# A change to a kernel

A Trainium2 kernel in raw Bass. Each change is traced through the code before it is run; then its result is given, and at the end why.

## The inputs

From the reference program:

~~~python
kernel_name = 'mk_decoder_preln_d1_seqx_r2_8773e6'
~~~

The reference program's inputs, by name, type and shape:

~~~text
x: float32 [8, 100, 512]
ctx_1024: float32 [8, 722, 512]
mask_SxS2_ik0: int32 [100, 722]
L0_attn_Wg: float32 [512, 512]
L0_attn_bg: float32 [512]
L0_attn_Wv: float32 [512, 512]
L0_attn_bv: float32 [512]
L0_attn_Wd: float32 [512, 512]
L0_attn_bd: float32 [512]
L0_xattn_Wq: float32 [512, 512]
L0_xattn_Wk: float32 [512, 512]
L0_xattn_Wv: float32 [512, 512]
L0_ffn_w_gate: float32 [2048, 512]
L0_ffn_w_up: float32 [2048, 512]
L0_ffn_w_down: float32 [512, 2048]
~~~

## The kernel

This version passes the check below. Parts that the changes do not touch are left out, as marked.

~~~python
from contextlib import ExitStack
import concourse.bass as bass
from concourse import mybir
ALU = mybir.AluOpType
ACT = mybir.ActivationFunctionType
AX = mybir.AxisListType
F32 = mybir.dt.float32
BF16 = mybir.dt.bfloat16
I16 = mybir.dt.int16
I32 = mybir.dt.int32
U8 = mybir.dt.uint8
F32R = mybir.dt.float32r
RADD = bass.bass_isa.ReduceOp.add
P = 128
# ... lines 15 to 17 left out
def decoder_layer(nc, x, ctx_rows, ctx_cols, mask, WgT, bg, WvT, bv, WdT, bd, Wq, Wk, WxvT,
                  w_gateT, w_upT, w_downT, out):
    B, S, D = x.shape
    T = ctx_rows.shape[1]
    I = w_gateT.shape[1]
    KD = D // P
    KI = I // P
    HB = B // 2
    HC = HB * S
    TT = (T + P - 1) // P
    TR = T - (TT - 1) * P
    TH = T // 2
    NC = I // 512
    QC = I * D // P // 2048
# ... lines 32 to 41 stand in the diff
            return ctx.enter_context(nc.sbuf_tensor(name, shape, dt))
        def sem(name):
            return ctx.enter_context(nc.semaphore(name))
        w_gate = sb("w_gate", [P, KD, I], BF16)
        w_up = sb("w_up", [P, KD, I], BF16)
        w_down = sb("w_down", [P, KI, D], BF16)
        x1 = sb("x1", [P, B, D], F32)
# ... lines 49 to 51 left out
        bias = sb("bias", [P, 3, KD], F32)
        wsum = sb("wsum", [P, 3, QC], F32)
# ... lines 54 to 69 left out
        hm4 = col[0:S, 20:20 + NC]
# ... lines 71 to 107 left out
        w_q = r_qk.at("w_q", [P, KD, D], F32)
        w_k = r_qk.at("w_k", [P, KD, D], F32)
# ... lines 110 to 128 left out
        wx_raw = r_qk.at("wx_raw", [P, KD, D], F32)
        wx_lo = r_qk.at("wx_lo", [P, KD, D], F32R, over=r_qk.start)
        wx_hi = r_qk.at("wx_hi", [P, KD, D], F32R)
# ... lines 132 to 165 left out
        res = [r_raw.at(f"res{i}", [P, D], F32) for i in range(2)]
        psS = ctx.enter_context(nc.psum_tensor("psS", [P, 2, 512], F32))
        bank = [psS[:, 0, :], psS[:, 1, :]]
        bank += [ctx.enter_context(nc.psum_tensor(f"bank{i}", [P, 512], F32))[:, :] for i in range(2, 8)]
        psT, psY = bank[6], bank[7]
        psTb, bank3b = psT.bitcast(BF16), bank[3].bitcast(BF16)
        x_in = [sem(f"x_in{h}") for h in range(2)]
# ... lines 173 to 179 stand in the diff
        ctx_in = [sem(f"ctx_in{i}") for i in range(2)]
        stored = [sem(f"stored{i}") for i in range(2)]
        id_zero = sem("id_zero")
        consts = sem("consts")
        bias_halved = sem("bias_halved")
        mask_ready = sem("mask_ready")
        st_step = sem("st_step")
# ... lines 187 to 192 left out
        hT_ready = sem("hT_ready")
        w_hi_ready = sem("w_hi_ready")
        w_ready = sem("w_ready")
        w_ready_p = sem("w_ready_p")
        m_mm = sem("m_mm")
        m_hi_ready = sem("m_hi_ready")
        m_ready = sem("m_ready")
        wx_hi_ready = sem("wx_hi_ready")
# ... lines 201 to 209 left out
        wabs = sem("wabs")
        wabs_v = sem("wabs_v")
# ... lines 212 to 263 left out
        HQ = NC + 4
# ... lines 265 to 280 left out
        def cols_of(e):
            return slice(e * P, (e + 1) * P)
        def as_f32(t):
            return t.bitcast(F32)
        block = ctx.enter_context(nc.Block())
        @block.sync
        def _(sp):
            def load_x(h):
# ... lines 289 to 300 stand in the diff
            sp.dma_start(raw0[:, :].rearrange("p (k o) -> p k o", k=KD), wT[0]).then_inc(raw_in[0], 16)
            sp.dma_start(mask_raw, mask).then_inc(mask_in, 16)
            for c in range(QC):
                if c == 2:
                    sp.wait_ge(m_mm, KD)
                sp.dma_start(raw_chunk(1, c), wT[1][:, c, :]).then_inc(raw_in[1], 16)
            sp.wait_ge(rounded, QC)
            sp.dma_start(raw0[:, :].rearrange("p (k o) -> p k o", k=KI), wT[2]).then_inc(raw_in[2], 16)
            def of_batch(t, b, what):
                return t[b] if isinstance(b, int) else t[bass.ds(b, 1), :, :].rearrange(f"o {what} -> (o {what.split()[0]}) {what.split()[1]}")
            def load_ctx_cols(b, hf):
                t0, t1 = TW[hf]
                sp.dma_start(ctxT_raw[:, :, t0:t1],
                             of_batch(ctx_cols, b, "d t")[:, t0:t1].rearrange("(k p) t -> p k t", p=P)).then_inc(ctxT_in[hf], 16)
            def load_ctx_rows(b, par):
                full = (TT - 1) * P
                src = of_batch(ctx_rows, b, "t d")
                sp.dma_start(ctx_raw[par][:, 0:TT - 1, :], src[0:full, :].rearrange("(k p) d -> p k d", p=P)).then_inc(ctx_in[par], 16)
                sp.dma_start(ctx_raw[par][0:TR, TT - 1, :], src[full:T, :]).then_inc(ctx_in[par], 16)
            def store(f, par):
                sp.wait_ge(res_ready, f + 1)
                sp.dma_start(of_batch(out, f, "s d"), res[par][0:S, :]).then_inc(stored[par], 16)
            for par in range(2):
                sp.sem_inc(stored[par], 16)
            sp.wait_ge(sru_mm, 6 * KD)
# ... lines 326 to 328 left out
            sp.wait_ge(rounded, 2 * QC)
            sp.dma_start(wx_raw[:, :, :], WxvT.rearrange("(k p) e -> p k e", p=P)).then_inc(xv_in, 16)
            def next_cols(b, hf):
                sp.wait_ge(s_mm[hf], b)
                load_ctx_cols(b, hf)
            def next_rows(b, par):
                sp.wait_ge(pv_mm, b - 1)
# ... lines 336 to 338 left out
            sp.wait_ge(q_mm, 2 * KD)
# ... lines 340 to 346 left out
            with sp.Fori(1, HB - 1) as j:
# ... lines 348 to 355 left out
            for par in range(2):
                sp.wait_ge(stored[par], 16 * (HB + 1))
        @block.gpsimd
        def _(pool):
# ... lines 360 to 367 left out
            def ln_rstd(n, h):
                b0 = h * HB
                pool.wait_ge(mv_ready, (n + 1) * HB)
                pool.tensor_scalar(veps[0:S, b0:b0 + HB], mv[0:S, b0:b0 + HB, 1], LN_EPS, None, ALU.add).then_inc(ve_ready, 1)
                pool.wait_ge(ve_ready, n + 1)
                pool.tensor_tensor(rstd[0:S, b0:b0 + HB], veps[0:S, b0:b0 + HB], minus_half[0:S, 0:HB],
                                   ALU.pow).then_inc(rstd_ready, 1)
# ... lines 375 to 377 left out
            def weights_lo(e):
                for i in range(3):
                    pool.wait_ge(w_hi_ready, 3 * e + i + 1)
                    pool.tensor_tensor(w_lo[:, i, :, cols_of(e)], w_raw[:, i, :, cols_of(e)], as_f32(w_hi[:, i, :, cols_of(e)]),
                                       ALU.subtract).then_inc(w_ready_p, 1)
# ... lines 383 to 387 left out
            def rows_lo(b, par, parts=(0, 1, 2)):
                for n in parts:
                    r, j0, j1 = ROW_PARTS[n]
                    pool.wait_ge(ctx_hi_ready, 3 * b + n + 1)
                    pool.tensor_tensor(ctx_lo[par][0:r, j0:j1, :], ctx_raw[par][0:r, j0:j1, :], as_f32(ctx_hi[0:r, j0:j1, :]),
                                       ALU.subtract).then_inc(ctx_ready, 1)
            def ln3_rstd(f):
                pool.wait_ge(mv3_ready, f + 1)
                pool.tensor_tensor(veps[0:S, 0:1], mv[0:S, 0, 1:2], eps[0:S, :], ALU.add).then_inc(ve3_ready, 1)
# ... lines 397 to 408 stand in the diff
            rows_lo(0, 0)
            cols_lo(1, 0)
            cols_lo(1, 1)
            rows_lo(1, 1)
            ln3_rstd(0)
            cols_lo(2, 0)
            cols_lo(2, 1)
            cols_lo(3, 0)
            def both(b, par):
                ln3_rstd(b - 1)
                rows_lo(b, par)
# ... lines 420 to 425 left out
            rows_lo(B - 2, 0)
            cols_lo(B - 1, 1)
            rows_lo(B - 1, 1, (0,))
            ln3_rstd(B - 2)
            rows_lo(B - 1, 1, (1, 2))
            ln3_rstd(B - 1)
        @block.tensor
        def _(pe):
            pe.wait_ge(consts, 2)
            def mm3(dst, w_hi, w_lo, x_hi, x_lo, start, stop):
                pe.matmul(dst, w_lo, x_hi, start=start, stop=False)
                pe.matmul(dst, w_hi, x_lo, start=False, stop=False)
                return pe.matmul(dst, w_hi, x_hi, start=False, stop=stop)
            def turn_rows(n):
                bk = bank[6 + n % 2]
                pe.wait_ge(h_ready, n + 1)
# ... lines 442 to 460 stand in the diff
                        pe.wait_ge(tanh_ready, 3 * (j - 2) + i + 1)
                    for k in range(KD):
                        mm = mm3(bank[3 * (j % 2) + i][:, 0:HC], w_hi[:, i, k, cols_of(e)], w_lo[:, i, k, cols_of(e)],
                                 hT_hi[h][:, k, :], hT_lo[h][:, k, :], k == 0, k == KD - 1)
                    mm.then_inc(sru_mm, 1)
            def turn_scan(j):
# ... lines 467 to 473 stand in the diff
                for b in range(HB):
                    t = pe.transpose(bk[0:S, cols_of(b)], scanT[:, e, b * S:(b + 1) * S], ident[:, :])
                t.then_inc(scan_turned, 1)
            def q_rows(h, t0, t1):
                if t0 == 0:
                    pe.wait_ge(hT_ready, B + (h + 1) * HB)
                for t in range(t0, t1):
                    if h == 0:
                        pe.wait_ge(tanh_ready, 3 * (2 * KD - 2) + t + 1)
                    elif t == 0:
                        pe.wait_ge(q_ready, KD)
                    for k in range(KD):
# ... lines 486 to 505 stand in the diff
            sru(2 * KD - 1, 0, 1)
            pe.wait_ge(x1_ready, KD + 2)
            turn_rows(B + 1)
            sru(2 * KD - 1, 1, 2)
            pe.wait_ge(hT_ready, B + 1)
            turn_rows(B + 2)
            sru(2 * KD - 1, 2, 3)
            pe.wait_ge(hT_ready, B + 2)
            turn_rows(B + 3)
            turn_scan(2 * KD - 2)
            q_rows(0, 0, 1)
            turn_scan(2 * KD - 1)
            q_rows(0, 1, KD)
            def scores(b, par, hf, k0=0, k1=KD, first=False):
# ... lines 520 to 528 left out
                for k in range(k0, k1):
                    mm = mm3(psS[0:S, hf, 0:t1 - t0], qs_hi[par][:, k, :], qs_lo[par][:, k, :],
                             ctxT_hi[:, k, t0:t1], ctxT_lo[:, k, t0:t1], k == 0, k == KD - 1)
                if k1 == KD:
                    mm.then_inc(s_mm[hf], 1)
# ... lines 534 to 539 left out
            def pv(b, par, first=False):
# ... lines 541 to 543 left out
                for n, (r, j0, j1) in enumerate(ROW_PARTS):
                    pe.wait_ge(ctx_ready, 3 * b + n + 1)
                    for j in range(j0, j1):
                        mm = mm3(psY[0:S, :], PT_hi[0:r, j, :], PT_lo[0:r, j, :], ctx_hi[0:r, j, :], ctx_lo[par][0:r, j, :],
                                 j == 0, j == TT - 1)
                mm.then_inc(pv_mm, 1)
            def turn_y(b):
                pe.wait_ge(ys_ready, b + 1)
                for k in range(KD):
                    t = pe.transpose(psT[:, k * S:(k + 1) * S], ys[0:S, cols_of(k)], ident[0:S, 0:S])
                t.then_inc(y_turned, 1)
            def xv(b):
                pe.wait_ge(yT_ready, b + 1)
                for k in range(KD):
                    mm = mm3(psY[0:S, :], yT_hi[:, k, :], yT_lo[:, k, :], wx_hi[:, k, :], wx_lo[:, k, :], k == 0, k == KD - 1)
                mm.then_inc(xv_mm, 1)
            def turn_q3(f, prev):
# ... lines 561 to 563 left out
                for k in range(KD):
                    t = pe.transpose(psTb[:, k * S:(k + 1) * S], q3b[0:S, cols_of(k)], ident_b[0:S, 0:S])
                t.then_inc(q3_turned, 1)
            def gate_up(f, c, first=False):
                if first and c == 0:
                    pe.wait_ge(tern_ready, 2 * QC)
                if c == 0:
                    pe.wait_ge(h3T_ready, f + 1)
                last = isinstance(f, int) and f == B - 1
                if c >= 2 and not last:
                    pe.wait_ge(hid_ready, NC * f + c - 1)
                if c >= 1 and last:
                    pe.wait_ge(hid_ready, NC * f + c - 2)
                for n, (w, done) in enumerate(((w_gate, gate_mm), (w_up, up_mm))):
                    if c == 1 and n == 1 and not (first or last):
                        pe.wait_ge(res_ready, f)
                    for k in range(KD):
                        mm = pe.matmul(gu_bank(f, c)[n][0:S, :], h3T[:, k, :], w[:, k, c * 512:(c + 1) * 512],
                                       start=(k == 0), stop=(k == KD - 1))
                    mm.then_inc(done, 1)
            def turn_hid(f, half, to):
                pe.wait_ge(hqb_ready, f + 1)
                for i in range(KI // 2):
                    n = half * KI // 2 + i
                    t = pe.transpose(to.bitcast(BF16)[:, i * S:(i + 1) * S], hq[0:S, cols_of(n)], ident_b[0:S, 0:S])
                t.then_inc(hid_turned, 1)
            def down(f, to):
                for i in range(KI):
                    if i % (KI // 2) == 0:
                        pe.wait_ge(hidT_ready, 2 * f + 1 + i // (KI // 2))
                    mm = pe.matmul(to[0:S, :], hidT[:, i, :], w_down[:, i, :], start=(i == 0), stop=(i == KI - 1))
                mm.then_inc(down_mm, 1)
            def both(b, f, par, npar):
# ... lines 597 to 602 left out
                for c in range(NC):
                    gate_up(f, c)
# ... lines 605 to 609 left out
                xv(b)
            for n in (B + HB, B + HB + 1):
                pe.wait_ge(x1_ready, 2 * KD)
                turn_rows(n)
            scores(0, 0, 0, first=True)
            for n in (B + HB + 2, B + HB + 3):
                pe.wait_ge(hT_ready, n - 1)
                turn_rows(n)
# ... lines 618 to 622 left out
            scores(1, 1, 1, 0, KD // 2)
            turn_y(0)
            scores(1, 1, 1, KD // 2, KD)
            pe.wait_ge(wx_ready, 1)
            xv(0)
            turn_p(1)
            pv(1, 1)
# ... lines 630 to 641 stand in the diff
                    b = j * 2 + u
                    both(b, b - 1, u, 1 - u)
            both(B - 2, B - 3, 0, 1)
            b, f = B - 1, B - 2
            turn_p(b)
            turn_hid(f - 1, 1, psT)
            down(f - 1, bank[5])
# ... lines 649 to 652 left out
            gate_up(f, 0)
            xv(b)
            for c in range(1, NC):
                gate_up(f, c)
            turn_q3(b, False)
            for c in range(NC):
                gate_up(b, c)
            pe.wait_ge(hid_ready, NC * b + 2)
# ... lines 661 to 666 left out
        @block.scalar
        def _(act):
            def rows_hi(n):
                h, b = n // HB % 2, n % HB
                act.wait_ge(h_turned, n + 1)
                act.activation(hT_hi[h][:, :, b * S:(b + 1) * S], bank[6 + n % 2][:, 0:KD * S].rearrange("p (k s) -> p k s", k=KD),
                               ACT.Copy).then_inc(hT_hi_ready, 1)
# ... lines 674 to 681 stand in the diff
            def sru_tanh(j, i0=0, i1=3):
                e = j % KD
                if j == 0:
                    act.wait_ge(bias_halved, 2)
                else:
                    act.wait_ge(scan_ready, j)
                for i, (dst, s) in list(enumerate(((tg, 0.5), (tv, 1.0), (td, 0.5))))[i0:i1]:
                    act.wait_ge(sru_mm, 3 * j + i + 1)
                    act.activation(dst[:, :], bank[3 * (j % 2) + i][:, 0:HC], ACT.Tanh,
                                   bias=bias[:, i, e:e + 1], scale=s).then_inc(tanh_ready, 1)
            def weight_abs(m, c):
                if c == 0:
                    act.wait_ge(raw_in[m], 16 if m != 1 else 16 * QC)
                if m == 2 and c == 0:
                    act.wait_ge(rounded, QC + 2)
# ... lines 697 to 713 stand in the diff
                    rows_hi(B)
                for m, c in ABS_AT.get(j, ()):
                    weight_abs(m, c)
            for i in range(3):
                sru_tanh(2 * KD - 1, i, i + 1)
                rows_hi(B + 1 + i)
            def cols_hi(b, hf):
                t0, t1 = TW[hf]
                act.wait_ge(ctxT_in[hf], b * 16 + 16)
                act.activation(ctxT_hi[:, :, t0:t1], ctxT_raw[:, :, t0:t1], ACT.Copy).then_inc(ctxT_hi_ready[hf], 1)
            def ctx_rows_hi(b, par, n, parts=(0, 1, 2)):
                act.wait_ge(ctx_in[par], n * 32 + 32)
                if not (isinstance(b, int) and b == 0):
                    act.wait_ge(pv_mm, b)
                for r, j0, j1 in (ROW_PARTS[i] for i in parts):
                    act.activation(ctx_hi[0:r, j0:j1, :], ctx_raw[par][0:r, j0:j1, :], ACT.Copy).then_inc(ctx_hi_ready, 1)
            def q_copy(h, t):
                act.wait_ge(q_mm, h * KD + t + 1)
                act.activation(qT[:, t, h * HC:(h + 1) * HC], bank[2 * h + t][:, 0:HC], ACT.Copy).then_inc(q_ready, 1)
            def q_hi(b, par, first=False):
                if not first:
                    act.wait_ge(s_mm[1], b - 1)
                act.activation(qs_hi[par][:, :, :], qT[:, :, bass.ds(b * S, S)], ACT.Copy).then_inc(qs_hi_ready, 1)
            def softmax(b, first=False):
                act.wait_ge(nmax_ready, b + 1)
                if not first:
                    act.wait_ge(p_turned, b)
                act.activation(pr[0:S, :], sm[0:S, :], ACT.Exp, bias=nmax, scale=SCALE, accum_out=rsum).then_inc(p_ready, 1)
            def p_hi(b, first=False):
# ... lines 743 to 745 left out
                for j0, n, k in PT_PARTS:
                    c0 = (j0 % 3) * S
                    act.activation(PT_hi[0:n, j0:j0 + k, :], psS[0:n, j0 // 3, c0:c0 + k * S].rearrange("p (k s) -> p k s", k=k),
                                   ACT.Copy).then_inc(PT_hi_ready, 1)
            def scale_y(b, first=False):
# ... lines 751 to 754 left out
                act.activation(ys[0:S, :], psY[0:S, :], ACT.Copy, scale=rinv).then_inc(ys_ready, 1)
            def y_hi(b, first=False):
# ... lines 757 to 759 left out
                act.activation(yT_hi[:, :, :], psT[:, 0:KD * S].rearrange("p (k s) -> p k s", k=KD), ACT.Copy).then_inc(yT_hi_ready, 1)
            def tanh_gate(f, c, par, first=False):
                if c == 0:
                    act.wait_ge(sg_ready, f + 1)
                act.wait_ge(gate_mm, NC * f + c + 1)
                if not (first and c < 2):
                    act.wait_ge(pg_ready, NC * f + c - 1)
                act.activation(tt[c % 2][0:S, :], gu_bank(f, c)[0][0:S, :], ACT.Tanh, scale=sg[par]).then_inc(t_ready, 1)
            def copy_hid(f, half, at):
# ... lines 769 to 771 left out
                act.activation(hidT[:, half * KI // 2:(half + 1) * KI // 2, :],
                               at.bitcast(BF16)[:, 0:KI // 2 * S].rearrange("p (k s) -> p k s", s=S),
                               ACT.Copy).then_inc(hidT_ready, 1)
            def both(b, f, n, par, fpar, left=2):
                p_hi(b)
                copy_hid(f - 1, 1, psT)
                ctx_rows_hi(b, par, n)
                if left > 1:
                    q_hi(b + 2, par)
                cols_hi(b + 1, 1)
                for c in range(NC):
                    tanh_gate(f, c, fpar)
                if left > 1:
                    cols_hi(b + 2, 0)
                scale_y(b)
                y_hi(b)
                if left > 1:
                    copy_hid(f, 0, bank[3])
                    softmax(b + 1)
                else:
                    ctx_rows_hi(b + 1, 1, HB - 1, (0,))
# ... lines 793 to 800 stand in the diff
            q_copy(0, 1)
            cols_hi(0, 1)
            q_copy(0, 2)
            q_copy(0, 3)
            act.wait_ge(q_ready, KD)
            q_hi(0, 0, first=True)
# ... lines 807 to 823 stand in the diff
            scale_y(0, first=True)
            ctx_rows_hi(1, 1, 0, (0,))
# ... lines 826 to 834 stand in the diff
            tanh_gate(0, 0, 0, first=True)
            y_hi(1)
# ... lines 837 to 844 stand in the diff
                    both(b, b - 1, j, u, 1 - u)
            both(B - 2, B - 3, HB - 1, 0, 1, left=1)
            b, f = B - 1, B - 2
            p_hi(b)
            copy_hid(f - 1, 1, psT)
            scale_y(b)
            y_hi(b)
            for c in range(NC):
                tanh_gate(f, c, 0)
            for c in range(NC):
# ... lines 855 to 860 left out
        def _(dve):
# ... lines 862 to 865 left out
            def normalise(n):
                b = n % B
                if n >= 2:
                    dve.wait_ge(h_turned, n - 1)
                dve.tensor_scalar(hst[n % 2][0:S, :], x1[0:S, b, :], mv[0:S, b, 0:1], rstd[0:S, b:b + 1],
                                  ALU.subtract, ALU.mult).then_inc(h_ready, 1)
            def rows_lo(n):
                h, b = n // HB % 2, n % HB
                dst = slice(b * S, (b + 1) * S)
                dve.wait_ge(hT_hi_ready, n + 1)
                dve.tensor_tensor(hT_lo[h][:, :, dst], bank[6 + n % 2][:, 0:KD * S].rearrange("p (k s) -> p k s", k=KD),
                                  as_f32(hT_hi[h][:, :, dst]), ALU.subtract).then_inc(hT_ready, 1)
# ... lines 878 to 885 stand in the diff
            def sru_scan(j):
                h, e = divmod(j, KD)
                dve.wait_ge(tanh_ready, 3 * j + 3)
                dve.scalar_tensor_tensor(tg[:, :], tg[:, :], 1.0, tv[:, :], ALU.add, ALU.mult).then_inc(xs_ready, 1)
                dve.tensor_scalar(td[:, :], td[:, :], 0.499, 0.5, ALU.mult, ALU.add).then_inc(a_raw, 1)
                dve.wait_ge(a_raw, j + 1)
                dve.memset(td[:, :].rearrange("p (b s) -> p b s", s=S)[:, :, 0:1], 0.0).then_inc(a_ready, 1)
# ... lines 893 to 895 left out
                    dve.wait_ge(scan_turned, j - KD + 1)
                dve.tensor_tensor_scan(scanT[:, e, :], td[:, :], tg[:, :], 0.0, ALU.mult, ALU.add).then_inc(scan_ready, 1)
            def add_scan(j):
                h, e = divmod(j, KD)
                dve.wait_ge(scan_turned, j + 1)
                v = x1[0:S, h * HB:(h + 1) * HB, cols_of(e)]
# ... lines 902 to 912 stand in the diff
                dve.tensor_scalar(wmean[:, m:m + 1], wall[:, m:m + 1], 1.0 / (I * D), CLIP_EPS, ALU.mult, ALU.max).then_inc(wstep, 1)
                dve.wait_ge(wstep, 2 * m + 1)
                dve.reciprocal(wscale[:, m:m + 1], wmean[:, m:m + 1]).then_inc(wscale_ready, 1)
                dve.wait_ge(wscale_ready, m + 1)
                dve.reciprocal(winv[:, m:m + 1], wscale[:, m:m + 1]).then_inc(wstep, 1)
            def weight_round(m, c):
                n = m * QC + c
                dve.tensor_scalar(tern_chunk(m, c).bitcast(I16), raw_chunk(m, c), wscale[:, m:m + 1], None, ALU.mult).then_inc(rounded, 1)
                dve.wait_ge(rounded, n + 1)
                dve.tensor_scalar(tern_chunk(m, c), tern_chunk(m, c).bitcast(I16), 1.0, -1.0, ALU.min, ALU.max).then_inc(tern_ready, 1)
# ... lines 923 to 925 left out
            dve.wait_ge(rstd_ready, 1)
            normalise(0)
            normalise(1)
            rows_lo(0)
            normalise(2)
            rows_lo(1)
# ... lines 932 to 958 stand in the diff
                    normalise(B)
                    normalise(B + 1)
                if j == 2 * KD - 2:
                    add_scan(j - 1)
# ... lines 963 to 973 stand in the diff
                        ln_stats(B + b, b)
                for m, c in ROUND_AT.get(j, ()):
                    if c == 0:
                        weight_sum(m)
                        weight_scale(m)
                    weight_round(m, c)
            rows_lo(B + 1)
            normalise(B + 3)
            rows_lo(B + 2)
# ... lines 983 to 988 stand in the diff
                ln_stats(B + b, b)
            def first_cols_lo(hf):
                t0, t1 = TW[hf]
                dve.wait_ge(ctxT_hi_ready[hf], 1)
                dve.tensor_tensor(ctxT_lo[:, :, t0:t1], ctxT_raw[:, :, t0:t1], as_f32(ctxT_hi[:, :, t0:t1]),
                                  ALU.subtract).then_inc(ctxT_ready[hf], 1)
# ... lines 995 to 997 left out
            def p_lo(b):
                for n, (j0, r, k) in enumerate(PT_PARTS):
                    c0 = (j0 % 3) * S
                    dve.wait_ge(PT_hi_ready, 3 * b + (1, 3, 3)[n])
                    dve.tensor_tensor(PT_lo[0:r, j0:j0 + k, :], psS[0:r, j0 // 3, c0:c0 + k * S].rearrange("p (k s) -> p k s", k=k),
                                      as_f32(PT_hi[0:r, j0:j0 + k, :]), ALU.subtract).then_inc(PT_ready, 1)
# ... lines 1004 to 1007 left out
            def softmax_max(b, hf, first=False):
                dve.wait_ge(s_mm[hf], b + 1)
                if hf == 0 and not first:
                    dve.wait_ge(p_ready, b)
                if hf == 1:
                    dve.wait_ge(sm_ready, b * 2 + 1)
                dve.sem_inc(passed, 1)
                t0, t1 = TW[hf]
                dve.tensor_tensor_reduce(out=sm[0:S, t0:t1], in0=psS[0:S, hf, 0:t1 - t0], in1=maskbias[0:S, t0:t1], scale=1.0,
                                         scalar=(-3e38, smax0)[hf], op0=ALU.add, op1=ALU.max,
                                         accum_out=(smax0, smax)[hf]).then_inc(sm_ready, 1)
                if hf == 1:
                    dve.wait_ge(sm_ready, b * 2 + 2)
                    dve.tensor_scalar(nmax, smax, -SCALE, None, ALU.mult).then_inc(nmax_ready, 1)
            def softmax_inv(b, first=False):
                dve.wait_ge(p_ready, b + 1)
                if not first:
                    dve.wait_ge(ys_ready, b)
                dve.reciprocal(rinv, rsum).then_inc(rinv_ready, 1)
# ... lines 1027 to 1036 left out
            def ln3_quant(f, par, first=False):
                n0 = LN3 * f
                dve.wait_ge(rstd3_ready, f + 1)
                dve.tensor_scalar(h3[0:S, :], x2[par][0:S, :], mv[0:S, 0, 0:1], rstd[0:S, 0:1],
                                  ALU.subtract, ALU.mult).then_inc(ln3_step, 1)
# ... lines 1042 to 1048 left out
                dve.tensor_scalar(s127, ra, 127.0, None, ALU.mult).then_inc(ln3_step, 1)
                dve.wait_ge(ln3_step, n0 + 6)
                dve.tensor_scalar(q3i[0:S, :], h3[0:S, :], s127, None, ALU.mult).then_inc(ln3_step, 1)
                dve.tensor_scalar(fac, am, 1.0 / 127.0, None, ALU.mult).then_inc(ln3_step, 1)
# ... lines 1053 to 1057 left out
                dve.tensor_scalar(sg[par], fac, winv[0:S, 0:1], 0.5, ALU.mult, ALU.mult).then_inc(sg_ready, 1)
                dve.tensor_scalar(cf0, fac, gu_inv[0:S, 0:1], 0.5, ALU.mult, ALU.mult).then_inc(ln3_step, 1)
                dve.wait_ge(ln3_step, n0 + 9)
                dve.tensor_scalar(cf[par], cf0, fac, None, ALU.mult).then_inc(ln3_step, 1)
            def copy_q3(f, first=False):
                dve.wait_ge(q3_turned, f + 1)
                if not first:
                    dve.wait_ge(up_mm, NC * f)
                dve.tensor_copy(h3T[:, :, :], psTb[:, 0:KD * S].rearrange("p (k s) -> p k s", k=KD)).then_inc(h3T_ready, 1)
            def hidden(f, c):
# ... lines 1068 to 1080 stand in the diff
                                  apply_absolute_value=True).then_inc(hq_step, 1)
            def quant_hidden(f, par, first=False):
                n0 = HQ * f + NC
                dve.wait_ge(hq_step, n0)
                dve.tensor_reduce(hm, hm4, AX.X, ALU.max).then_inc(hq_step, 1)
                dve.wait_ge(hq_step, n0 + 1)
                dve.wait_ge(ln3_step, LN3 * f + LN3)
                dve.tensor_scalar(ha, hm, cf[par], CLIP_EPS, ALU.mult, ALU.max).then_inc(hq_step, 1)
# ... lines 1089 to 1091 left out
                dve.tensor_scalar(hsc, hr, cf[par], 127.0, ALU.mult, ALU.mult).then_inc(hsc_ready, 1)
# ... lines 1093 to 1095 left out
                dve.tensor_scalar(hqi[0:S, :], hid[0:S, :], hsc, None, ALU.mult).then_inc(hqi_ready, 1)
                dve.tensor_scalar(fo[par], ha, winv[0:S, 2:3], 1.0 / 127.0, ALU.mult, ALU.mult).then_inc(hq_step, 1)
                dve.wait_ge(hqi_ready, f + 1)
                dve.tensor_scalar(hq[0:S, :], hqi[0:S, :], 127.0, -128.0, ALU.min, ALU.max).then_inc(hqb_ready, 1)
            def result(f, par, stores, at=bank[5]):
# ... lines 1101 to 1103 left out
                dve.scalar_tensor_tensor(res[par][0:S, :], at[0:S, :], fo[par], x2[par][0:S, :], ALU.mult, ALU.add).then_inc(res_ready, 1)
            def hidden_all(f):
                for c in range(NC):
                    hidden(f, c)
            def both(b, f, par, fpar, stores, left=2):
                ln3_stats(f, fpar)
                p_lo(b)
                ln3_quant(f, fpar)
                copy_q3(f)
                result(f - 1, par, stores)
                softmax_max(b + 1, 0)
                if left > 1:
                    q_lo(b + 2, par)
                softmax_inv(b)
                hidden_all(f)
                quant_hidden(f, fpar)
# ... lines 1120 to 1125 stand in the diff
            normalise(13)
            q_lo(0, 0)
            rows_lo(12)
# ... lines 1129 to 1142 stand in the diff
            for c in range(QC):
                weight_round(2, c)
# ... lines 1145 to 1153 stand in the diff
            dve.wait_ge(wstep, 7)
            ln3_stats(0, 0)
            p_lo(1)
            softmax_inv(1)
            ln3_quant(0, 0, first=True)
            copy_q3(0, first=True)
# ... lines 1160 to 1170 stand in the diff
                    both(b, b - 1, u, 1 - u, j - 1)
            both(B - 2, B - 3, 0, 1, HB - 2, left=1)
# ... lines 1173 to 1181 stand in the diff
            ln3_stats(b, 1)
            hidden(f, 1)
            ln3_quant(b, 1)
            copy_q3(b)
            for c in range(2, NC):
                hidden(f, c)
            quant_hidden(f, 0)
# ... lines 1189 to 1192 left out
def kernel(**inputs):
# ... lines 1194 to 1202 left out
    laid = {
# ... lines 1204 to 1213 left out
        "Wq": a["L0_xattn_Wq"],
        "Wk": a["L0_xattn_Wk"],
# ... lines 1216 to 1230 left out
~~~

## The check

Each version is built for the chip and then run in the instruction-level simulator with its race detector on. The run must end, and the outputs must be finite and agree with the reference within bounds. A version can fail by a data race, a semaphore race, a deadlock, NaN or inf, wrong values, a read of memory that it has not written, or a refusal by the build. The simulator fills memory that was never written with NaN and refuses most reads of bytes that still belong to an earlier tile.

## Change 1, to the kernel above

~~~diff
--- before.py
+++ after.py
@@ -32,10 +32,10 @@
     SCALE = float(D) ** -0.5
     assert T % 2 == 0 and TH < 512 and HC <= 512
     ROW_PARTS = ((P, 0, 3), (P, 3, TT - 1), (TR, TT - 1, TT))
-    ABS_AT = {0: [(0, 0), (0, 1)], 2: [(1, 0), (1, 1)], 3: [(1, 2), (1, 3)], 5: [(2, 0)], 6: [(2, 1)]}
-    ABS_V = [(0, 2), (0, 3)]
-    ABS_COUNT = [2, 6, 10]
-    ROUND_AT = {1: [(0, 0), (0, 1)], 2: [(0, 2), (0, 3)], 3: [(1, 0)], 4: [(1, 1)], 5: [(1, 2)]}
+    ABS_AT = {2: [(0, 0), (0, 1)], 4: [(1, 0), (1, 1)], 5: [(1, 2)], 6: [(2, 0)]}
+    ABS_V = {2: [(0, 2), (0, 3)], 4: [(1, 3)]}
+    ABS_COUNT = [(2, 2), (5, 3), (9, 3)]
+    ROUND_AT = {3: [(0, 0), (0, 1)], 4: [(0, 2), (0, 3)], 5: [(1, 0), (1, 1)]}
     assert QC == 4 and KD == 4 and HB == 4
     with ExitStack() as ctx:
         def sb(name, shape, dt):
@@ -173,7 +173,7 @@
         bias_in = sem("bias_in")
         mask_in = sem("mask_in")
         sru_w_in = [sem(f"sru_w_in{i}") for i in range(3)]
-        qk_in = sem("qk_in")
+        qk_in = [sem(f"qk_in{k}") for k in range(KD)]
         xv_in = sem("xv_in")
         raw_in = [sem(f"raw_in{i}") for i in range(3)]
         ctxT_in = [sem(f"ctxT_in{i}") for i in range(2)]
@@ -289,12 +289,12 @@
                 sp.dma_start(x1[0:S, h * HB:(h + 1) * HB, :],
                              x[h * HB:(h + 1) * HB].rearrange("b s d -> s b d")).then_inc(x_in[h], 16)
             load_x(0)
-            sp.dma_start(w_q[:, :, :], Wq.rearrange("(k p) e -> p k e", p=P)).then_inc(qk_in, 16)
-            sp.dma_start(w_k[:, :, :], Wk.rearrange("(k p) e -> p k e", p=P)).then_inc(qk_in, 16)
+            for k in range(KD):
+                sp.dma_start(w_q[:, k, :], Wq[cols_of(k), :]).then_inc(qk_in[k], 16)
+                sp.dma_start(w_k[:, k, :], Wk[cols_of(k), :]).then_inc(qk_in[k], 16)
             for i, w in enumerate((WgT, WvT, WdT)):
                 sp.dma_start(w_raw[:, i, :, :], w.rearrange("(k p) e -> p k e", p=P)).then_inc(sru_w_in[i], 16)
-                if i == 0:
-                    load_x(1)
+            load_x(1)
             for j, bb in enumerate((bg, bv, bd)):
                 sp.dma_start(bias[:, j, :], bb).then_inc(bias_in, 16)
             wT = [w.rearrange("(k p) o -> p k o", p=P) for w in (w_gateT, w_upT, w_downT)]
@@ -397,12 +397,13 @@
                 pool.wait_ge(ve3_ready, f + 1)
                 pool.tensor_tensor(rstd[0:S, 0:1], veps[0:S, 0:1], minus_half[0:S, 0:1], ALU.pow).then_inc(rstd3_ready, 1)
             ln_rstd(0, 0)
+            weights_lo(1)
             ln_rstd(1, 1)
             weights_lo(2)
+            weights_lo(3)
             weight_total(0)
-            weights_lo(3)
+            ln_rstd(2, 0)
             weight_total(1)
-            ln_rstd(2, 0)
             ln_rstd(3, 1)
             cols_lo(0, 1)
             weight_total(2)
@@ -442,19 +443,19 @@
                 for k in range(KD):
                     t = pe.transpose(bk[:, k * S:(k + 1) * S], hst[n % 2][0:S, cols_of(k)], ident[0:S, 0:S])
                 t.then_inc(h_turned, 1)
-            def m_product(t):
-                if t == 0:
-                    pe.wait_ge(qk_in, 32)
-                for k in range(KD):
+            def m_product(k):
+                pe.wait_ge(qk_in[k], 32)
+                for t in range(KD):
                     mm = pe.matmul(bank[t][:, 0:D], w_q[:, k, cols_of(t)], w_k[:, k, :], start=(k == 0), stop=(k == KD - 1))
-                mm.then_inc(m_mm, 1)
+                    if k == KD - 1:
+                        mm.then_inc(m_mm, 1)
             def sru(j, i0=0, i1=3):
                 h, e = divmod(j, KD)
                 for i in range(i0, i1):
-                    if h == 0 and e < 2:
-                        pe.wait_ge(w_ready, 3 * e + i + 1)
+                    if h == 0 and e == 0:
+                        pe.wait_ge(w_ready, i + 1)
                     elif h == 0:
-                        pe.wait_ge(w_ready_p, 3 * (e - 2) + i + 1)
+                        pe.wait_ge(w_ready_p, 3 * (e - 1) + i + 1)
                     if j < 2:
                         pe.wait_ge(m_ready, min(3 * j + i + 1, KD))
                     else:
@@ -467,7 +468,9 @@
                 h, e = divmod(j, KD)
                 bk = bank[6 + e % 2]
                 pe.wait_ge(scan_ready, j + 1)
-                if j >= 2 * KD - 2:
+                if j < 2:
+                    pe.wait_ge(hT_ready, B - 1 + e % 2)
+                elif j >= 2 * KD - 2:
                     pe.wait_ge(hT_ready, B + 3 + e % 2)
                 elif j >= 2:
                     pe.wait_ge(x1_ready, j - 1)
@@ -486,20 +489,28 @@
                         mm = mm3(bank[2 * h + t][:, 0:HC], M_hi[:, k, cols_of(t)], M_lo[:, k, cols_of(t)],
                                  hT_hi[h][:, k, :], hT_lo[h][:, k, :], k == 0, k == KD - 1)
                     mm.then_inc(q_mm, 1)
+            m_product(0)
             turn_rows(0)
             turn_rows(1)
-            for t in range(KD):
-                m_product(t)
-                if t != 1:
-                    for n in ((2, 3), (), (4, 5), (6, 7))[t]:
-                        pe.wait_ge(hT_ready, n - 1)
-                        turn_rows(n)
+            m_product(1)
+            for n in (2, 3):
+                pe.wait_ge(hT_ready, n - 1)
+                turn_rows(n)
+            m_product(2)
+            m_product(3)
             pe.wait_ge(hT_ready, HB)
             for j in range(2 * KD - 1):
                 if j == KD:
                     pe.wait_ge(hT_ready, B)
                 sru(j)
-                if j >= 1:
+                if j < 2:
+                    for n in (HB + 2 * j, HB + 2 * j + 1):
+                        pe.wait_ge(hT_ready, n - 1)
+                        turn_rows(n)
+                elif j == 2:
+                    turn_scan(0)
+                    turn_scan(1)
+                else:
                     turn_scan(j - 1)
             pe.wait_ge(x1_ready, KD + 1)
             turn_rows(B)
@@ -630,12 +641,13 @@
             turn_q3(0, False)
             gate_up(0, 0, first=True)
             turn_y(1)
-            for c in range(1, NC):
-                gate_up(0, c, first=True)
+            gate_up(0, 1, first=True)
             scores(2, 0, 0)
+            gate_up(0, 2, first=True)
+            gate_up(0, 3, first=True)
             scores(2, 0, 1)
+            xv(1)
             turn_hid(0, 0, bank[3])
-            xv(1)
             pe.wait_ge(tern_ready, 3 * QC)
             with pe.Fori(1, HB - 1) as j:
                 for u in range(2):
@@ -674,8 +686,8 @@
             def m_hi(t):
                 act.wait_ge(m_mm, t + 1)
                 act.activation(M_hi[:, t, :], bank[t][:, 0:D], ACT.Copy).then_inc(m_hi_ready, 1)
-            def weights_hi(e):
-                for i in range(3):
+            def weights_hi(e, i0=0, i1=3):
+                for i in range(i0, i1):
                     if e == 0:
                         act.wait_ge(sru_w_in[i], 16)
                     act.activation(w_hi[:, i, :, cols_of(e)], w_raw[:, i, :, cols_of(e)], ACT.Copy).then_inc(w_hi_ready, 1)
@@ -697,17 +709,17 @@
                 act.activation(tern_chunk(m, c), raw_chunk(m, c), ACT.Abs, accum_out=wsum[:, m, c:c + 1]).then_inc(wabs, 1)
             for n in range(HB):
                 rows_hi(n)
+            weights_hi(0, 0, 2)
             for t in range(3):
                 m_hi(t)
-            rows_hi(HB)
-            rows_hi(HB + 1)
-            weights_hi(0)
+            weights_hi(0, 2, 3)
             m_hi(3)
-            rows_hi(HB + 2)
-            rows_hi(HB + 3)
             weights_hi(1)
             for j in range(2 * KD - 1):
                 sru_tanh(j)
+                if j < 2:
+                    rows_hi(HB + 2 * j)
+                    rows_hi(HB + 2 * j + 1)
                 if j + 2 < KD:
                     weights_hi(j + 2)
                 if j == 2 * KD - 2:
@@ -793,8 +805,8 @@
                     softmax(b + 1)
                     copy_hid(f, 0, bank[3])
                     ctx_rows_hi(b + 1, 1, HB - 1, (1, 2))
-            weight_abs(2, 2)
-            weight_abs(2, 3)
+            for c in range(1, QC):
+                weight_abs(2, c)
             act.wait_ge(scan_ready, 2 * KD)
             q_copy(0, 0)
             cols_hi(0, 0)
@@ -807,17 +819,18 @@
             rows_hi(B + HB)
             rows_hi(B + HB + 1)
             q_hi(1, 1, first=True)
-            ctx_rows_hi(0, 0, 0)
+            ctx_rows_hi(0, 0, 0, (0, 1))
             rows_hi(B + HB + 2)
             rows_hi(B + HB + 3)
+            ctx_rows_hi(0, 0, 0, (2,))
             softmax(0, first=True)
-            act.wait_ge(xv_in, 16)
-            act.activation(wx_hi[:, :, :], wx_raw[:, :, :], ACT.Copy).then_inc(wx_hi_ready, 1)
             q_copy(1, 0)
             cols_hi(1, 0)
             q_copy(1, 1)
             cols_hi(1, 1)
             q_copy(1, 2)
+            act.wait_ge(xv_in, 16)
+            act.activation(wx_hi[:, :, :], wx_raw[:, :, :], ACT.Copy).then_inc(wx_hi_ready, 1)
             q_hi(2, 0)
             q_copy(1, 3)
             p_hi(0, first=True)
@@ -826,9 +839,9 @@
             y_hi(0, first=True)
             softmax(1)
             ctx_rows_hi(1, 1, 0, (1, 2))
-            cols_hi(2, 0)
             act.wait_ge(q_ready, 2 * KD)
             p_hi(1)
+            cols_hi(2, 0)
             cols_hi(2, 1)
             q_hi(3, 1)
             scale_y(1)
@@ -837,8 +850,8 @@
             for c in range(1, NC):
                 tanh_gate(0, c, 0, first=True)
             cols_hi(3, 0)
+            softmax(2)
             copy_hid(0, 0, bank[3])
-            softmax(2)
             with act.Fori(1, HB - 1) as j:
                 for u in range(2):
                     b = j * 2 + u
@@ -878,8 +891,8 @@
             def m_lo(t):
                 dve.wait_ge(m_hi_ready, t + 1)
                 dve.tensor_tensor(M_lo[:, t, :], bank[t][:, 0:D], as_f32(M_hi[:, t, :]), ALU.subtract).then_inc(m_ready, 1)
-            def weights_lo(e):
-                for i in range(3):
+            def weights_lo(e, i0, i1):
+                for i in range(i0, i1):
                     dve.wait_ge(w_hi_ready, 3 * e + i + 1)
                     dve.tensor_tensor(w_lo[:, i, :, cols_of(e)], w_raw[:, i, :, cols_of(e)], as_f32(w_hi[:, i, :, cols_of(e)]),
                                       ALU.subtract).then_inc(w_ready, 1)
@@ -902,11 +915,11 @@
                 dve.scalar_tensor_tensor(v, bank[6 + e % 2][0:S, :].rearrange("s (b e) -> s b e", b=HB), 0.5, v,
                                          ALU.mult, ALU.add).then_inc(x1_ready, 1)
             def weight_abs(m, c):
-                dve.wait_ge(raw_in[m], 16)
+                dve.wait_ge(raw_in[m], 16 if m != 1 else 16 * QC)
                 dve.tensor_reduce(wsum[:, m, c:c + 1], raw_chunk(m, c), AX.X, ALU.add, apply_absolute_value=True).then_inc(wabs_v, 1)
             def weight_sum(m):
-                dve.wait_ge(wabs, ABS_COUNT[m])
-                dve.wait_ge(wabs_v, len(ABS_V))
+                dve.wait_ge(wabs, ABS_COUNT[m][0])
+                dve.wait_ge(wabs_v, ABS_COUNT[m][1])
                 dve.tensor_reduce(wtot[:, m:m + 1], wsum[:, m, :], AX.X, ALU.add).then_inc(wtot_ready, 1)
             def weight_scale(m):
                 dve.wait_ge(wall_ready, m + 1)
@@ -932,27 +945,20 @@
             normalise(3)
             rows_lo(2)
             rows_lo(3)
+            weights_lo(0, 0, 2)
+            for t in range(3):
+                m_lo(t)
+            weights_lo(0, 2, 3)
+            m_lo(3)
+            dve.wait_ge(bias_in, 48)
+            for i in (0, 2):
+                dve.tensor_scalar(bias[:, i, :], bias[:, i, :], 0.5, None, ALU.mult).then_inc(bias_halved, 1)
             dve.wait_ge(x_in[1], 16)
             for b in range(HB, B):
                 ln_stats(b, b)
-            m_lo(0)
             dve.wait_ge(rstd_ready, 2)
             normalise(4)
             normalise(5)
-            m_lo(1)
-            m_lo(2)
-            rows_lo(4)
-            normalise(6)
-            rows_lo(5)
-            normalise(7)
-            dve.wait_ge(bias_in, 48)
-            for i in (0, 2):
-                dve.tensor_scalar(bias[:, i, :], bias[:, i, :], 0.5, None, ALU.mult).then_inc(bias_halved, 1)
-            weights_lo(0)
-            m_lo(3)
-            rows_lo(6)
-            rows_lo(7)
-            weights_lo(1)
             for j in range(2 * KD - 1):
                 if j == KD + 1:
                     dve.wait_ge(rstd_ready, 3)
@@ -963,11 +969,20 @@
                     rows_lo(B)
                     normalise(B + 2)
                 sru_scan(j)
-                if 1 <= j < 2 * KD - 2:
+                if j == 0:
+                    rows_lo(4)
+                    normalise(6)
+                    rows_lo(5)
+                    normalise(7)
+                if j == 1:
+                    rows_lo(6)
+                    rows_lo(7)
+                if j == 2:
+                    add_scan(0)
+                if 2 <= j < 2 * KD - 2:
                     add_scan(j - 1)
-                if j == 0:
-                    for m, c in ABS_V:
-                        weight_abs(m, c)
+                for m, c in ABS_V.get(j, ()):
+                    weight_abs(m, c)
                 if j == KD:
                     dve.wait_ge(x1_ready, KD)
                     for b in range(HB):
@@ -983,6 +998,7 @@
             rows_lo(B + 3)
             sru_scan(2 * KD - 1)
             add_scan(2 * KD - 2)
+            weight_round(1, 2)
             add_scan(2 * KD - 1)
             dve.wait_ge(x1_ready, 2 * KD)
             for b in range(HB, B):
@@ -1068,13 +1084,13 @@
                 hc = hid[0:S, c * 512:(c + 1) * 512]
                 dve.wait_ge(t_ready, NC * f + c + 1)
                 dve.scalar_tensor_tensor(hc, tt[c % 2][0:S, :], 1.0, gu_bank(f, c)[0][0:S, :], ALU.add, ALU.mult).then_inc(pg_ready, 1)
-                if c > 0:
+                if c > 1:
                     hidden_max(f, c - 1)
                 dve.wait_ge(pg_ready, NC * f + c + 1)
                 dve.wait_ge(up_mm, NC * f + c + 1)
                 dve.tensor_tensor(hc, hc, gu_bank(f, c)[1][0:S, :], ALU.mult).then_inc(hid_ready, 1)
-                if c == NC - 1:
-                    hidden_max(f, c)
+                if c in (1, NC - 1):
+                    hidden_max(f, (0, NC - 1)[c > 1])
             def hidden_max(f, c):
                 dve.wait_ge(hid_ready, NC * f + c + 1)
                 dve.tensor_reduce(hm4[:, c:c + 1], hid[0:S, c * 512:(c + 1) * 512], AX.X, ALU.max,
@@ -1120,6 +1136,7 @@
                 y_lo(b)
                 softmax_max(b + 1, 1)
             weight_sum(2)
+            weight_round(1, 3)
             first_cols_lo(0)
             dve.wait_ge(rstd_ready, 4)
             normalise(12)
@@ -1129,14 +1146,13 @@
             normalise(14)
             rows_lo(13)
             normalise(15)
-            weight_round(1, 3)
             q_lo(1, 1)
             dve.wait_ge(mask_in, 16)
             dve.tensor_scalar(maskbias[0:S, :], mask_raw, 0.0, MASKED, ALU.is_equal, ALU.mult).then_inc(mask_ready, 1)
+            rows_lo(14)
+            rows_lo(15)
             dve.wait_ge(mask_ready, 1)
             softmax_max(0, 0, first=True)
-            rows_lo(14)
-            rows_lo(15)
             softmax_max(0, 1, first=True)
             softmax_inv(0, first=True)
             weight_scale(2)
@@ -1145,9 +1161,9 @@
             dve.wait_ge(wstep, 6)
             dve.tensor_tensor(gu_inv[:, :], winv[:, 0:1], winv[:, 1:2], ALU.mult).then_inc(wstep, 1)
             q_lo(2, 0)
+            p_lo(0)
             dve.wait_ge(wx_hi_ready, 1)
             dve.tensor_tensor(wx_lo[:, :, :], wx_raw[:, :, :], as_f32(wx_hi[:, :, :]), ALU.subtract).then_inc(wx_ready, 1)
-            p_lo(0)
             softmax_max(1, 0)
             y_lo(0)
             softmax_max(1, 1)
@@ -1160,11 +1176,12 @@
             q_lo(3, 1)
             hidden(0, 0)
             y_lo(1)
-            for c in range(1, NC):
-                hidden(0, c)
+            hidden(0, 1)
+            softmax_max(2, 0)
+            hidden(0, 2)
+            hidden(0, 3)
+            softmax_max(2, 1)
             quant_hidden(0, 0, first=True)
-            softmax_max(2, 0)
-            softmax_max(2, 1)
             with dve.Fori(1, HB - 1) as j:
                 for u in range(2):
                     b = j * 2 + u
@@ -1173,9 +1190,9 @@
             b, f = B - 1, B - 2
             ln3_stats(f, 0)
             p_lo(b)
+            softmax_inv(b)
             ln3_quant(f, 0)
             copy_q3(f)
-            softmax_inv(b)
             result(f - 1, 1, HB - 2)
             y_lo(b)
             hidden(f, 0)
~~~

### Trace

1. The diff in order.
- Tables: `ABS_AT`, `ABS_V`, `ABS_COUNT`, `ROUND_AT` shift the absolute sums and roundings to later trips.
- `qk_in` becomes one semaphore per k; Wq and Wk load in row blocks; `load_x(1)` moves after the weights.
- Pool: `weights_lo(1)` is added, and `ln_rstd(2, 0)` precedes `weight_total(1)`.
- PE: `m_product` goes k-outer over banks 0 to 3; `sru` waits on `w_ready_p` from e = 1; `turn_rows(4..7)` enter trips 0 and 1; `turn_scan(0)` and `(1)` go to trip 2; scores and `xv(1)` move.
- ACT: `weights_hi` splits; `rows_hi(4..7)`, `wx_hi`, `cols_hi(2, 0)`, `softmax(2)` and context rows move.
- DVE: matching moves, `hidden_max` reordering, later `weight_round(1, 2)` and earlier `(1, 3)`, `p_lo(0)` before `wx_lo`, `softmax_inv` earlier in the tail.

2. Can `qk_in[k]` pass early? Two DMAs add 16 each, and `pe.wait_ge(qk_in[k], 32)` needs both full counts. The Trainium skill (DMA page) says partial counts prove nothing; 32 is the full total of both, so both have landed. `Wq[cols_of(k), :]` is rows kP to kP+127, the same rows as `(k p) e -> p k e`. `cols_of` is defined ahead of the block.

3. Do four open accumulation groups destroy each other? For k=0, `start` is set once in each of `bank[0]` to `bank[3]`. The skill's PSUM page confines the clearing to one bank, and each t has its own. `m_mm` rises 1, 2, 3, 4 at k=3 in t order, and matmuls complete in program order, so `m_hi(t)` waiting for t+1 reads a finished bank. SP's `wait_ge(m_mm, KD)` still means that every w_q/w_k read is done.

4. Weight halves: DVE supplies `w_ready` 1 to 3 for e=0; Pool supplies `w_ready_p` 1 to 9 for e=1, 2, 3. PE asks `i + 1` at e=0, then 1..3, 4..6, 7..9 through `3 * (e - 1) + i + 1`. Pool's waits `3 * e + i + 1` follow ACT's `w_hi_ready` order. The counts agree.

5. Startup cycle? ACT runs `rows_hi(0..3)`, two weights_hi parts, `m_hi(0..2)`, the third part, `m_hi(3)`, `weights_hi(1)`. DVE mirrors it: two weights_lo, `m_lo(0..2)`, one more, `m_lo(3)`. PE finishes all products after `turn_rows(3)`, which needs `hT_ready` 2. Pool passes `weights_lo(1)` once ACT issues `weights_hi(1)`, then `ln_rstd(1, 1)` on `mv_ready` 8, which DVE produces after `m_lo(3)`. DVE then takes `rstd_ready` 2. No cycle.

6. Trips 0 and 1. PE `sru(0)` has `hT_ready` 4, then `turn_rows(4)` waits 3 and `(5)` waits 4. DVE has issued `normalise(4)`, `(5)`; after `sru_scan(0)` come `rows_lo(4)`, `normalise(6)` (h_turned 5), `rows_lo(5)`, `normalise(7)` (6). ACT runs `rows_hi(4)`, `(5)` before `weights_hi(2)`; PE's `sru(1)` needs only `weights_lo(1)` and `m_ready` 4, from `m_lo(3)`. In trip 1, `turn_rows(6)` waits 5 and `(7)` waits 6. At j=4 `hT_ready` 8 is available. This order progresses.

7. Can `turn_scan(0)` overwrite bank 6 while rows 6 are read? It now waits `hT_ready, B - 1 + e % 2`: 7 for bank 6 and 8 for bank 7. `rows_lo(6)` gives 7 after its own wait on ACT's read, so both readers are finished. At j=3 `turn_scan(2)` waits `x1_ready` 1, from `add_scan(0)`, which DVE runs in trip 2. At j=4 `add_scan(3)` precedes the wait for x1_ready 4.

8. Sums. ACT order gives wabs 2 after j=2, 4 after j=4, 5 after j=5, 6 after j=6, and 9 after `range(1, QC)`. DVE gives wabs_v 2 then 3. `[(2, 2), (5, 3), (9, 3)]` matches each prefix. `weight_sum(0)` is at j=3, `(1)` at j=5. DVE's `(1, 3)` read waits 64, all four chunks.

9. Could Pool block `weight_total`? `weight_total(0)` follows `weights_lo(3)`, whose w_hi comes in ACT trip 1, before j=3. `ln_rstd(2, 0)` needs mv_ready 12, filled at DVE j=4, and feeds the rstd_ready 3 wait at j=5. `weight_total(1)` then serves j=5's scale. In the opposite order DVE would stop at j=5, but the moved line avoids it.

10. Does ACT's `weight_abs(2, 0)` at j=6 write early? It waits raw_in[2] and `rounded, QC + 2` = 6. DVE reaches 6 at j=5 with `(1, 0)`, `(1, 1)`. raw0 is reloaded after rounded 4, in j=4, when all chunks of m=0 were consumed. `weight_round(1, 2)`, `(1, 3)` follow in index order, giving 7 and 8; wx_raw's DMA waits 8. The definitions of `raw_chunk` and `tern_chunk` are left out.

11. Cross-attention start. DVE now runs `rows_lo(14)`, `(15)` before `softmax_max(0, 0)`; PE issues `scores(0, 0, 0)` before those turns, which wait for hT_ready 13 and 14 and h_ready 15 and 16, so nothing circles. ACT's split context rows add `ctx_hi_ready` in order 1, 2, 3. `wx_hi` precedes `p_hi(0)`; DVE does `p_lo(0)` then `wx_lo`; PE needs wx_ready only at `xv(0)`.

12. Scores of batch 2. PE: `gate_up(0, 1)`, scores hf 0, chunks 2 and 3, scores hf 1, `xv(1)`, `turn_hid`. DVE: `hidden(0, 1)`, `softmax_max(2, 0)`, `hidden` 2 and 3, `softmax_max(2, 1)`, quant. Chunk 2 needs hid_ready 1, chunk 3 needs 2, both from earlier DVE lines. ACT issued `cols_hi(2, 0)` and `(2, 1)` before the gates, and Pool reaches cols_lo(2, ·) after `ln3_rstd(0)`, which does not need these scores. ACT's `softmax(2)` then `copy_hid` matches DVE's maximum before quant. `xv(1)` needs only `y_lo(1)`. `scores` waits for psS in left-out lines.

13. `hidden_max` calls: c=1 ends with index 0; c=2 takes 1; c=3 takes 2 then 3. Four increments, each column once, hid_ready c+1 met each time. `quant_hidden` waits `HQ * f + 4`. In the tail `softmax_inv(b)` waits p_ready b+1 and ys_ready b, both produced in the preceding `both`.

14. No fault follows. The riskiest new access is `turn_scan(0)` into bank 6, closed by `pe.wait_ge(hT_ready, B - 1 + e % 2)`. Left-out aliases and the waits in `scores` keep some doubt. The forecast is that the version passes.

Verdict before the run: it passes the check (chance of passing: 83 in 100).

### Result

The version passed the check.

## Why change 1 passed

A near version deadlocked:

~~~text
DeadlockException: Deadlock detected!
simulate(): machine quiescent with 17 timeline(s) still parked — deadlock:
  Core 0: DVE waits for PL, PL waits for DVE.
  The program has branches, so an instruction said to be still to come may never run.
  Core 0: DVE is stuck at I-2651 (EventSemaphore, just before kernel.py:883): rstd_ready (Sem128) is 2 and must be >= 3. PL I-287 (TensorTensor, kernel.py:373) would add 1, 
~~~

From that version to this one:

~~~diff
--- before.py
+++ after.py
@@ -403,6 +403,6 @@
             weights_lo(3)
             weight_total(0)
+            ln_rstd(2, 0)
             weight_total(1)
-            ln_rstd(2, 0)
             ln_rstd(3, 1)
             cols_lo(0, 1)
~~~

The break that the near run shows is Pool's queue order. `ROUND_AT` now holds `5: [(1, 0), (1, 1)]`, so DVE runs `weight_sum(1)` only in trip 5. That same trip opens, at `j == KD + 1`, with `dve.wait_ge(rstd_ready, 3)`. The third `rstd_ready` increment comes from `ln_rstd(2, 0)`. In this version it stands ahead of `weight_total(1)`, and its own wait, `mv_ready` 12, is met by the statistics DVE computes in trip 4. Pool therefore raises `rstd_ready` to 3, DVE passes, and `weight_sum(1)` then feeds `weight_total(1)`.

The near version has the two Pool calls the other way round. Its run reports `rstd_ready (Sem128) is 2 and must be >= 3`: the 2 are from `ln_rstd(0, 0)` and `ln_rstd(1, 1)`. The missing increment is `PL I-287 (TensorTensor, kernel.py:373)`, likely the `ALU.pow` in `ln_rstd(2, 0)`. The message says "DVE waits for PL, PL waits for DVE". The cut-off text does not show Pool's wait; the body of `weight_total` is left out, so its wait on `weight_sum(1)` is likely. The rule comes from the code and the message: an engine cannot reach an increment queued behind a wait that needs work which the waiter issues only after its own wait.

On a chip. No chip run of this version is shown, and a pass in the simulator leaves that open.

The trace in hindsight. The forecast was right. Step 9 decided it: "In the opposite order DVE would stop at j=5" is the stop the near run reports. Recounted: `mv_ready` (2+1)*4 = 12, the `wabs` counts 2, 5 and 9, `rounded` 6 then 8, and the bank wait B-1 = 7 for `turn_scan(0)` all agree. Step 9 rested on the unprinted body of `weight_total`, step 10 on the unprinted `raw_chunk` and `tern_chunk`, step 12 on waits left out of `scores`. The pass settles those doubts for the simulator's check. Step 14 picked `turn_scan(0)` as the riskiest access; the near run shows the Pool order to be a break point, and no run tests the bank wait alone.

To carry over. When a schedule table moves a producer such as `weight_sum(1)` to a later trip, check the waits ahead of it in that trip. For each, check that the other engine's matching increment is not queued behind an instruction that needs the moved producer.
